# A change to a kernel

A Trainium2 kernel in raw Bass. Each change is traced through the code before it is run; then its result is given, and at the end why.

## The inputs

The reference program's inputs, by name, type and shape:

~~~text
L0_attn_x: float32 [1, 2048, 128]
L0_attn_Wq: float32 [16, 128, 64]
L0_attn_Wk: float32 [16, 128, 64]
L0_attn_Wv: float32 [16, 128, 64]
L0_attn_Wp: float32 [1024, 128]
L0_attn_bp: float32 [128]
L0_attn_rel_table: float32 [33, 16]
L0_ffn_w_gate: float32 [352, 128]
L0_ffn_w_up: float32 [352, 128]
L0_ffn_w_down: float32 [128, 352]
~~~

## The kernel

This version passes the check below. Parts that the changes do not touch are left out, as marked.

~~~python
from contextlib import ExitStack
import concourse.bass as bass
from concourse import mybir
F32 = mybir.dt.float32
F16 = mybir.dt.float16
BF16 = mybir.dt.bfloat16
I32 = mybir.dt.int32
ALU = mybir.AluOpType
ACT = mybir.ActivationFunctionType
AX = mybir.AxisListType
P = 128
T = 2048
C = 128
H = 16
D = 64
I = 352
BLOCK = 16
MAX_REL = 16
NT = T // P
NC4 = T // 512
NCH = T // 256
BAND = P + MAX_REL
VW = 2 * D + 2
BIG = 2.0 ** 100
MASK = -(2.0 ** 64)
LINE = 2 * P + MAX_REL
EPS = 1e-5
ROUND = 1.5 * 2.0 ** 22
GROUPS = []
# ... lines 30 to 33 left out
NG = len(GROUPS)
LAST_GROUP = [max(g for g in range(NG) if GROUPS[g][0] == c) for c in range(NCH)]
def group_columns(g):
    _, tiles = GROUPS[g]
    return tiles[-1][1] + tiles[-1][2]
# ... lines 39 to 49 left out
BANDED = [g for g in range(NG) if band_regions(g)]
def banded_through(g):
    return sum(1 for x in BANDED if x <= g)
def max_items(tiles):
    items = [([(i, 512 * n, 512, 0)], [4 * i + n]) for i in tiles for n in range((i + 1) // 4)]
    items += [([(i, 512 * ((i + 1) // 4), 384, 0)], [4 * i + (i + 1) // 4]) for i in tiles if i % 4 == 2]
    for keys in (256, 128):
        pair = [i for i in tiles if (i + 1) % 4 == keys // P]
        items.append(([(i, 512 * ((i + 1) // 4), keys, keys * n) for n, i in enumerate(pair)],
                      [4 * i + (i + 1) // 4 for i in pair]))
    return items
NM0 = len(max_items(range(NT // 2)))
MAX_ITEMS = max_items(range(NT // 2)) + max_items(range(NT // 2, NT))
NM = len(MAX_ITEMS)
FIRST_PARTS = ((0, 8), (8, 12), (12, 16))
FIRST_ITEMS, FIRST_ENDS = [], []
# ... lines 66 to 68 left out
NM_FIRST = len(FIRST_ITEMS)
assert NM % 2 == 0 and NM_FIRST % 2 == 0
def items_of(h):
    return MAX_ITEMS if h else FIRST_ITEMS
def part_ends(h):
    return (NM0, NM) if h else FIRST_ENDS
def tile_part(h, part):
    a, b = FIRST_PARTS[part] if h == 0 else (NT // 2 * part, NT // 2 * part + NT // 2)
    return slice(a, b)
def items_before(h, n):
    return NM_FIRST + NM * (h - 1) + n if h else n
def parts_before(h, part):
    return len(FIRST_PARTS) + 2 * (h - 1) + part if h else part
HI_LAG, LO_LAG, LAG = 1, 2, 4
NR = 4
MAX_AT = 2
SPLIT_SLOT = 6
QUANT_AT = {(1, 9): 0, (1, 12): 1, (1, 13): 2, (1, 16): 3, (1, 17): 4, (3, 9): 5, (3, 12): 6, (3, 13): 7, (3, 16): 8, (3, 17): 9,
            (7, 9): 10, (7, 16): 11, (9, 9): 12, (9, 16): 13, (11, 9): 14, (11, 16): 15, (13, 9): 16, (13, 12): 17, (13, 16): 18,
            (14, 9): 19}
ODD_USES = {1: ("proj", 1, 3), 2: ("mt", 0, 1), 7: ("tr", 0, 0), 9: ("proj", 2, 0), 11: ("mt", 1, 0), 12: ("tr", 0, 1),
            15: ("proj", 2, 1), 17: ("tr", 0, 2), 19: ("proj", 2, 2)}
EVEN_USES = {1: ("proj", 1, 3), 2: ("mt", 0, 1), 5: ("tr", -1, 3), 7: ("v", 2, 0), 9: ("proj", 2, 0), 10: ("mt", 1, 0),
             12: ("v", 2, 1), 14: ("v", 2, 2), 15: ("proj", 2, 1), 17: ("v", 2, 3), 19: ("proj", 2, 2)}
LAST_EVEN = {1: ("proj", 1, 3), 2: ("mt", 0, 1), 5: ("tr", -1, 3), 10: ("mt", 1, 0), 12: ("wt", 0, 0), 14: ("wt", 0, 1),
             17: ("wt", 0, 2)}
FIRST_HEAD = {0: ("proj", 1, 0), 1: ("proj", 1, 1), 2: ("proj", 1, 2), 3: ("mt", 0, 1), 4: ("proj", 1, 3), 7: ("v", 2, 0),
              9: ("mt", 0, 2), 11: ("proj", 2, 0), 12: ("v", 2, 1), 13: ("mt", 1, 0), 14: ("v", 2, 2), 15: ("proj", 2, 1),
              17: ("v", 2, 3), 19: ("proj", 2, 2)}
FIRST_ATTEND = (3, 4, 6, 8, 9, 11, 13, 15)
ITEM_COUNTS = [2, 1, 2, 1, 1, 2, 2, 2, 2, 3, 2, 2, 1, 2, 2, 2, 1, 2, 2, 2]
ITEMS_AT = [list(range(sum(ITEM_COUNTS[:k]), sum(ITEM_COUNTS[:k + 1]))) for k in range(NG)]
assert sum(ITEM_COUNTS) == NM
FIRST_COUNTS = [4, 4, 4, 0, 3, 3, 3, 4, 3] + [3] * 10 + [2]
assert sum(FIRST_COUNTS[:3]) == FIRST_ENDS[1] - FIRST_ENDS[0] and sum(FIRST_COUNTS[:9]) == NM_FIRST - FIRST_ENDS[0]
assert sum(FIRST_COUNTS[9:]) == sum(ITEM_COUNTS[:NG - MAX_AT])
def slot_items(u, heads):
    h, s = divmod(u, NG)
    if h == 0:
        a = sum(FIRST_COUNTS[:s]) + FIRST_ENDS[0]
        return [(0, n) if n < NM_FIRST else (1, n - NM_FIRST) for n in range(a, a + FIRST_COUNTS[s])]
    head = h if s < MAX_AT else h + 1
    return [(head, n) for n in ITEMS_AT[(s - MAX_AT) % NG]] if head < heads else []
LAST_FIRST_USE = ("mt", 0, 0)
def bank_use(u, heads=10 ** 9):
    h, s = divmod(u, NG)
    uses = FIRST_HEAD if h == 0 else LAST_EVEN if h == H - 2 else ODD_USES if h % 2 else EVEN_USES
    kind, dh, c = uses.get(s, (None, 0, 0))
    hh = h + dh
    if kind is None or hh < 0 or hh >= heads:
        return None
    return kind, hh, c
def use_before(u, heads):
    u -= 1
    while u >= 0 and not bank_use(u, heads):
        u -= 1
    return bank_use(u, heads) if u >= 0 else LAST_FIRST_USE
def layer_kernel(nc, x, wq, wk, wv, wp, bp, rel_table, w_gate, w_up, w_down, out):
    max_dram = nc.dram_tensor("max_scratch", (2, T), F16, kind="Internal").ap()
    band_dram = nc.dram_tensor("band_scratch", (2, H, LINE), F32, kind="Internal").ap()
    with ExitStack() as ctx:
        def sb(name, shape, dt=F32):
            return ctx.enter_context(nc.sbuf_tensor(name, shape, dt))
        def pb(name, cols):
            return ctx.enter_context(nc.psum_tensor(name, [P, cols], F32))
        def sem(name):
            return ctx.enter_context(nc.semaphore(name))
# ... lines 136 to 140 left out
        xt = sb("x_channels", [P, T])
# ... lines 142 to 149 left out
        x16 = sb("x_parts", [P, 2, T], F16)
# ... lines 151 to 162 left out
        on = sb("out_pair", [P, NT, P])
        mxp = sb("max_parts", [P, NT, 4])
# ... lines 165 to 179 left out
        wv16 = sb("wv_parts", [P, 2, H * D], F16)
# ... lines 181 to 183 left out
        wp_sb = sb("wp", [P, H // 2, C])
        bp_sb = sb("bp", [P, C])
# ... lines 186 to 203 left out
        s_x, s_w = units[:, 0:1], units[:, 4:5]
# ... lines 205 to 216 left out
        wq_all, wv_sb = pf[:, H * BAND:H * BAND + H * D], hf[:, 0:H * D]
        wk_all = vs[1][:].bitcast(F32)[:, 0:H * D]
        keys_in_sb = hf[:, H * D:H * D + H * BAND]
        band_rows = hf[:, 3400:3400 + 2 * LINE].rearrange("p (s j) -> p s j", s=2)
        v_bank = [st[1][:, 0:512], st[1][:, 512:1024], ov[:, 0:512], st[0][:, 512:1024]]
        top_bank = [st[0][:, 512:1024], st[1][:, 512:1024], st[0][:, 0:512]]
        TOPS = [(4, 5), (5, 8), (8, 9)]
        first_bank = [mx[:, 0:512], mx[:, 512:1024], ov[:, 0:512], misc[:, 0:512]]
        def ot(pair):
            v = vo[:].rearrange("p (q two) n -> p q (two n)", two=2)
            return v[:, bass.ds(pair, 1), 0:T].rearrange("p q n -> p (q n)")
        x_in = [sem(f"x_in{c}") for c in range(NC4)]
        w_in, wv_in, t_in, small_in = [sem("wq_in"), sem("wk_in")], sem("wv_in"), sem("t_in"), sem("small_in")
        table_in, consts = sem("table_in"), sem("consts")
        xt_ready, xt_done = sem("xt_ready"), sem("xt_done")
        stat_ready, top_ps, top_rd, bc_ps, scales_ready = (sem(n) for n in ("stat_ready", "top_ps", "top_rd", "bc_ps", "scales_ready"))
        band_ps, band_row, band_out, band_in = sem("band_ps"), sem("band_row"), sem("band_out"), sem("band_in")
        bmax_ready, xbp_ready = sem("bmax_ready"), sem("xbp_ready")
        keys_in, bkey_ready, band_done = sem("keys_in"), sem("bkey_ready"), sem("band_done")
        v_ready, v_hi, v_lo = sem("v_ready"), sem("v_hi"), sem("v_lo")
        units_ready, f_ready, all_scales = sem("units_ready"), sem("f_ready"), sem("all_scales")
        wv_high, wv_low, wv_units_ready, x_unit_ready = (sem(n) for n in ("wv_high", "wv_low", "wv_units_ready", "x_unit_ready"))
        wquant, wt_ready, wt_done = sem("wquant"), sem("wt_ready"), sem("wt_done")
        dve = sem("dve_chain")
        w_mul, w_high, w_low = sem("w_mul"), sem("w_high"), sem("w_low")
        w_place = sem("w_place")
        w_units_ready, x_high, x_low = sem("w_units_ready"), sem("x_high"), sem("x_low")
        w_loaded = [sem("w_loaded0"), sem("w_loaded1")]
        v_loaded = [sem("v_loaded0"), sem("v_loaded1")]
        proj_ready, qk_hi, qk_lo = sem("proj_ready"), sem("qk_hi_done"), sem("qk_lo_done")
        shuf = [sem(f"shuffled{c}") for c in range(2)]
        mx_filled, mx_reduced, m16_ready = sem("mx_filled"), sem("mx_reduced"), sem("m16_ready")
        mxt_ready = sem("mxt_ready")
# ... lines 250 to 262 left out
        def at(i, h, per, k):
            return i * (2 * per) + (h * per + k)
        def held(eng, value):
            if not isinstance(value, int):
                eng.compute_val(value)
            return value
        def load_w(sp, i, h):
            p = h % 2
            for n, w in enumerate((wq, wk)):
                src = w[bass.ds(i * 2 + h, 1), :, :].rearrange("o c d -> (o c) d")
                sp.dma_start(wqk[p][:, D * n:D * n + D], src).then_inc(w_loaded[p], 16)
        def shuffle_high(sp, h, half):
            p, cols = h % 2, slice(1024 * half, 1024 * half + 1024)
            both = ops[0:D, 2 + p:8:4, cols]
            sp.dma_start(both, t_hi[D:P, cols].rearrange("p (o n) -> p o n", o=1).to_broadcast([D, 2, 1024]))\
                .then_inc(shuf[half], 16)
            sp.dma_start(ma[p][0:D, cols], t_hi[0:D, cols]).then_inc(shuf[half], 16)
            sp.dma_start(ma[p][D:P, cols], t_hi[0:D, cols]).then_inc(shuf[half], 16)
        def shuffle_low(sp, h, half):
            p, cols = h % 2, slice(1024 * half, 1024 * half + 1024)
            sp.dma_start(sa[p][D:P, cols], t_lo[D:P, cols]).then_inc(shuf[half], 16)
            sp.dma_start(mb[p][0:D, cols], t_lo[0:D, cols]).then_inc(shuf[half], 16)
        def shuffle(sp, i, h, half):
            sp.wait_ge(qk_lo, at(i, h, NC4, 2 * half + 2))
            if h >= 2:
                sp.wait_ge(st_ready, at(i, h - 1, NG, 0))
            shuffle_high(sp, h, half)
            shuffle_low(sp, h, half)
        def write_max(sp, h, part):
            tiles = tile_part(h, part)
            n = tiles.stop - tiles.start
            sp.wait_ge(mt_done, parts_before(h, part) + 1)
            row = max_dram[h % 2, P * tiles.start:P * tiles.stop].rearrange("(t p) -> t p", p=P)
            sp.dma_start(row, m_rows[0:n, part, :]).then_inc(max_out[part], 16)
        def spread_max(sp, h, part):
            tiles = tile_part(h, part)
            cols = slice(P * tiles.start, P * tiles.stop)
            sp.wait_ge(max_out[part], 16 if part == 2 else 16 * (h + 1))
            if h:
                sp.wait_ge(st_ready, at(0, h - 1, NG, 1))
            row = max_dram[h % 2:h % 2 + 1, cols]
            sp.dma_start(mb[h % 2][D:P, cols], row.to_broadcast([D, cols.stop - cols.start])).then_inc(mb_done[part], 16)
        def load_v(sp, i, h):
            p = h % 2
            sp.wait_ge(v_lo, NC4 * (i + h // 2 + 1))
            if h >= 2:
                sp.wait_ge(pv_done, at(i, h - 1, NG, 0))
            pair = v16[:, NT * (h - p):NT * (h - p) + 2 * NT, :].rearrange("p (t two) w -> p t two w", two=2)
            sp.dma_start(vs[p][:].rearrange("p (t w) -> p t w", w=VW), pair[:, :, p, :]).then_inc(v_loaded[p], 16)
        def fetch(sp, i, h, more=True):
# ... lines 313 to 333 left out
        def misc_free(pe, i, event):
# ... lines 335 to 343 left out
            else:
                pe.wait_ge(tr_done, i * NC4 + ((h - 1) // 2 * NC4 + c + 1))
        def project(pe, i, h, c):
            p = h % 2
            cols = slice(512 * c, 512 * c + 512)
            if h == 0:
                pe.wait_ge(w_loaded[0], 32)
                pe.matmul(first_bank[c], wqk[0][:], xt[:, cols], start=True, stop=True).then_inc(proj_ready, 1)
                return
            pe.wait_ge(w_low, at(i, h, 1, 0))
            for n, (a, b) in enumerate(((0, 0), (0, 1), (1, 0))):
                last = pe.matmul(misc[:, 0:512], w16[:, p, a, :], x16[:, b, cols], start=(n == 0), stop=(n == 2))
            last.then_inc(proj_ready, 1)
        def project_v(pe, i, h, c, bank=None):
            bank = misc[:, 0:512] if bank is None else bank
            q = i + h // 2
            for n in range(4):
                t = slice((4 * c + n) * P, (4 * c + n) * P + P)
                for k, (a, b) in enumerate(((0, 0), (0, 1), (1, 0))):
                    last = pe.matmul(bank[:, P * n:P * n + P], x16[:, a, t], wv16[:, b, P * q:P * q + P],
                                     start=(k == 0), stop=(k == 2))
            last.then_inc(v_ready, 1)
        def max_fill(pe, i, h, n):
            p = h % 2
            segs, _ = items_of(h)[n]
            pe.wait_ge(shuf[0 if n < NM0 else 1], 80 * (h + 1))
            if h or n >= 2:
                pe.wait_ge(mx_reduced, items_before(h, n) - 1)
            bank = mx[:, 512 * (n % 2):512 * (n % 2) + 512]
            for t, key, keys, col in segs:
                end = (t + 1) * P
                own = key <= t * P < key + keys
                beside = not own and key <= t * P - MAX_REL < key + keys
                last = pe.matmul(bank[:, col:col + keys], ma[p][:, t * P:t * P + P], sa[p][:, key:key + keys],
                                 start=True, stop=not (own or beside))
                if own:
                    a = max(key, t * P - MAX_REL) if t else 0
                    b0 = a - (t * P - MAX_REL)
                    last = pe.matmul(bank[:, col + a - key:col + end - key], idb[:],
                                     bias_max[:, bass.ds(i * 2 + h, 1), b0:BAND].rearrange("p o n -> p (o n)"),
                                     start=False, stop=True)
                if beside:
                    a = t * P - MAX_REL
                    last = pe.matmul(bank[:, col + a - key:col + keys], idb[:],
                                     bias_max[:, bass.ds(i * 2 + h, 1), 0:MAX_REL].rearrange("p o n -> p (o n)"),
                                     start=False, stop=True)
            last.then_inc(mx_filled, 1)
        def turn_max(pe, i, h, part):
            tiles = tile_part(h, part)
            pe.wait_ge(m16_ready, parts_before(h, part) + 1)
            pe.matmul(misc[0:tiles.stop - tiles.start, 0:P], m16[:, tiles], id16[:], start=True, stop=True).then_inc(mt_ready, 1)
# ... lines 395 to 437 left out
        def turn_out(pe, i, h, c):
            pe.wait_ge(norm_done, at(i, h, NCH, 2 * c + 2))
            for n in range(4):
                last = pe.transpose(misc[:, P * n:P * n + P], on[:, 4 * c + n, :], id32[:])
            last.then_inc(tr_ready, 1)
        def qk_high(act, i, h, c):
            act.wait_ge(proj_ready, at(i, h, NC4, c + 1))
            if h:
                act.wait_ge(shuf[c // 2], i * 160 + 80 * h)
            act.activation(t_hi[:, 512 * c:512 * c + 512], misc[:, 0:512] if h else first_bank[c], ACT.Copy,
                           scale=s_p if h else s_q).then_inc(qk_hi, 1)
        V_SCALE = 2.0 ** -15 / C
        def v_high(act, i, h, c, bank=None):
            bank = misc[:, 0:512] if bank is None else bank
            q = i + h // 2
            act.wait_ge(v_ready, NC4 * q + c + 1)
            n = 2 * (NT * q + 4 * c)
            act.activation(v16[:, n:n + 8, 0:D], bank.rearrange("p (n d) -> p n d", d=D), ACT.Copy, scale=V_SCALE).then_inc(v_hi, 1)
        def v_low(v, i, h, c, bank=None):
            bank = misc[:, 0:512] if bank is None else bank
            q = i + h // 2
            v.wait_ge(v_hi, NC4 * q + c + 1)
            n = 2 * (NT * q + 4 * c)
            v.scalar_tensor_tensor(v16[:, n:n + 8, D + 1:2 * D + 1], bank.rearrange("p (n d) -> p n d", d=D), V_SCALE,
                                   v16[:, n:n + 8, 0:D], ALU.mult, ALU.subtract).then_inc(v_lo, 1)
        def keep_max(v, i, h, part):
            tiles = tile_part(h, part)
            n = tiles.stop - tiles.start
            v.wait_ge(mt_ready, parts_before(h, part) + 1)
            if h:
                v.wait_ge(max_out[part], 16 * h)
            v.tensor_copy(m_rows[0:n, part, :], misc[0:n, 0:P]).then_inc(mt_done, 1)
        def keep_out(v, i, h, c):
            v.wait_ge(tr_ready, i * NC4 + ((h - 1) // 2 * NC4 + c + 1))
            v.tensor_copy(ot(i + (h - 1) // 2)[:, 512 * c:512 * c + 512], misc[:, 0:512]).then_inc(tr_done, 1)
# ... lines 473 to 484 left out
        def exps(act, i, h, g):
            if g in BANDED:
                act.wait_ge(band_done, at(i, h, len(BANDED), banded_through(g)))
            else:
                act.wait_ge(st_ready, at(i, h, NG, g + 1))
            if h or g >= NR:
                act.wait_ge(lo_done, at(i, h, NG, g - NR + 1))
            n = group_columns(g)
            act.activation(pr[:, g % NR, 0:n], st[g % 2][:, 0:n], ACT.Exp, scale=exp_scale).then_inc(exp_done, 1)
        def prob_high(act, i, h, g):
            act.wait_ge(exp_done, at(i, h, NG, g + 1))
            if h or g >= 4:
                act.wait_ge(pv_done, at(i, h, NG, g - 3))
            n = group_columns(g)
            act.activation(ph[g % 4][:, 0:n], pr[:, g % NR, 0:n], ACT.Copy).then_inc(hi_done, 1)
        def split_w(pool, i, h):
            p = h % 2
            w16_free = held(pool, at(i, h - 2, NC4, NC4)) if h >= 2 else 0
            mul = held(pool, at(i, h, 1, 0))
            last = held(pool, at(i, h - 1, 1, 0)) if h >= 2 else 0
            pool.wait_ge(w_loaded[p], i * 32 + (h // 2 + 1) * 32)
            if h >= 2:
                pool.wait_ge(w_low, last)
                pool.wait_ge(proj_ready, w16_free)
            pool.tensor_tensor(w_scaled[:], wqk[p][:], w_units[:], ALU.mult).then_inc(w_mul, 1)
            pool.tensor_tensor(w16[:, p, 0, :], wqk[p][:], w_units[:], ALU.mult).then_inc(w_high, 1)
            pool.wait_ge(w_mul, mul)
            pool.wait_ge(w_high, mul)
            pool.tensor_tensor(w16[:, p, 1, :], w_scaled[:], w16[:, p, 0, :], ALU.subtract).then_inc(w_low, 1)
        def prob_low(pool, i, h, g):
            pool.wait_ge(hi_done, at(i, h, NG, g + 1))
            n = group_columns(g)
            pool.tensor_tensor(pl[g % 4][:, 0:n], pr[:, g % NR, 0:n], ph[g % 4][:, 0:n], ALU.subtract).then_inc(lo_done, 1)
        def qk_low(v, i, h, c):
            v.wait_ge(qk_hi, at(i, h, NC4, c + 1))
            cols = slice(512 * c, 512 * c + 512)
            v.scalar_tensor_tensor(t_lo[:, cols], misc[:, 0:512] if h else first_bank[c], s_p if h else s_q, t_hi[:, cols], ALU.mult, ALU.subtract)\
                .then_inc(qk_lo, 1)
        def max_reduce(v, i, h, n):
            segs, outs = items_of(h)[n]
            v.wait_ge(mx_filled, items_before(h, n) + 1)
            keys, a = segs[0][2], 512 * (n % 2)
            flat = mxp[:].rearrange("p t n -> p (t n)")
            if len(segs) == 1:
                dst, src = flat[:, outs[0]:outs[0] + 1], mx[:, a:a + keys]
            else:
                dst = flat[:, outs[0]:outs[1] + 1:outs[1] - outs[0]]
                src = mx[:, a:a + 2 * keys].rearrange("p (s k) -> p s k", k=keys)
            v.tensor_reduce(dst, src, AX.X, ALU.max).then_inc(mx_reduced, 1)
        def max_combine(v, i, h, part):
            rows = tile_part(h, part)
            v.wait_ge(mx_reduced, items_before(h, part_ends(h)[part]))
            v.tensor_reduce(mxt[:, rows], mxp[:, rows, :], AX.X, ALU.max).then_inc(mxt_ready, 1)
            v.wait_ge(mxt_ready, parts_before(h, part) + 1)
            if h:
                v.wait_ge(mt_ready, parts_before(h - 1, 2 if h == 1 and part else part) + 1)
            v.tensor_scalar(m16[:, rows], mxt[:, rows], 2.0 ** -21, None, ALU.mult, ALU.max, accum_out=mx_top[:]).then_inc(m16_ready, 1)
        def normalise(v, i, h, c):
            v.wait_ge(pv_done, at(i, h, NG, LAST_GROUP[c] + 1))
# ... lines 544 to 553 left out
        def lagged(u, lag):
            return divmod(u - lag, NG)
# ... lines 556 to 601 left out
        def quantise(v, n):
            half, step = divmod(n, 5)
            part, step = half % 2, 5 * (half // 2) + step
            a, b = ((0, 6 * C), (6 * C, 6 * C + I))[part]
            if n == 0:
                v.wait_ge(t_in, 16 * 7)
            else:
                v.wait_ge(wquant, n)
            fp4_step(v, wraw[:, a:b], wraw[:, a:b], wraw[:, a:b], wb, a, b, step).then_inc(wquant, 1)
# ... lines 611 to 619 left out
        def keep_weights(act, i, h, n):
            act.wait_ge(wt_ready, n + 1)
            if n < 2:
                act.activation(wgu[:, I * n:I * n + I], misc[:, 0:I], ACT.Copy).then_inc(wt_done, 1)
            else:
                act.activation(wd[:, 0:2, :].rearrange("p k c -> p (k c)"), misc[:, 0:2 * C], ACT.Copy)
                act.activation(wd[0:rest, 2, :], misc[0:rest, 2 * C:3 * C], ACT.Copy).then_inc(wt_done, 1)
        rest = I - 2 * P
        def attend_bank(c):
            return bank_b if c == 1 else bank_a
        def attend(pe, c, first, end):
            bank = attend_bank(c)
            if first == 0:
                if c < 2:
                    pe.wait_ge(mx_reduced, items_before(H, 0))
                else:
                    pe.wait_ge(xn_rd, c - 1 if c == 2 else c)
            for k in range(first, end):
                pe.wait_ge(tr_done, NC4 * k + c + 1)
                for t in range(4):
                    a = 512 * c + P * t
                    pe.matmul(bank[:, P * t:P * t + P], ot(k)[:, a:a + P], wp_sb[:, k, :], start=(k == t == 0), stop=False,
                              skip_group_check=True)
            if end == H // 2:
                if c == 0:
                    pe.wait_ge(xbp_ready, 1)
                for t in range(4):
                    last = pe.matmul(bank[:, P * t:P * t + P], id32[:], xb[:, 4 * c + t, :], start=False, stop=True,
                                     skip_group_check=True)
                last.then_inc(att_ready, 1)
        def bank_b_free(pe, x_kept, hid_kept):
            if x_kept:
                pe.wait_ge(xqt_rd, x_kept)
            if hid_kept:
                pe.wait_ge(hqt_rd, hid_kept)
# ... lines 655 to 665 left out
        def keep_x(act, c):
            act.wait_ge(xqt_ps, c + 1)
            if c > 1:
                act.wait_ge(gu_ps, 4 * (c - 1))
            act.activation(xqt[c % 2], bank_b if c else misc[:, 0:512], ACT.Copy).then_inc(xqt_rd, 1)
        def gate_up(pe, c, t):
            b = st[t % 2]
# ... lines 673 to 683 left out
        def silu(act, c, t):
            act.wait_ge(gu_ps, 4 * c + t + 1)
            if c:
                act.wait_ge(ha_rd, 2 * c - 1 + t // 2)
            act.activation(hid[:, I * t:I * t + I], st[t % 2][:, 0:I], ACT.Silu).then_inc(silu_rd, 1)
        n_links = [0]
        def link(v, ins):
            n_links[0] += 1
            ins.then_inc(dve, 1)
            v.wait_ge(dve, n_links[0])
        def stats(v, c, bank, ready, s):
            v.wait_ge(ready, c + 1)
            for n in range(4):
                last = v.bn_stats(bn[:, s + n, :], bank[:, P * n:P * n + P])
            link(v, last)
            for n in range(4):
                last = v.bn_aggr(mv[:, s + n, :], bn[:, s + n, :])
            last.then_inc(var_rd, 1)
        def stats_x(v, c):
            stats(v, c, attend_bank(c), att_ready, 0)
        def stats_z(v, c):
            stats(v, c, ov, z_ps, 4)
        def root(act, b, s):
            act.wait_ge(var_rd, b + 1)
            if b == 0:
                act.wait_ge(consts, EPS_SET)
            act.activation(ve[:, s:s + 4], mv[:, s:s + 4, 1], ACT.Sqrt, bias=floor[:, 1:2]).then_inc(std_rd, 1)
        def centre(v, b, s):
            v.wait_ge(std_rd, b + 1)
            link(v, v.reciprocal(rstd[:, s:s + 4], ve[:, s:s + 4]))
            v.scalar_tensor_tensor(shift[:, s:s + 4], mv[:, s:s + 4, 0], -1.0, rstd[:, s:s + 4], ALU.mult, ALU.mult).then_inc(shift_rd, 1)
        def norm_x(act, b, c):
            act.wait_ge(shift_rd, b + 1)
            for t in range(4):
                last = act.activation(xb[:, 4 * c + t, :], attend_bank(c)[:, P * t:P * t + P], ACT.Identity, bias=shift[:, t:t + 1],
                                      scale=rstd[:, t:t + 1])
            last.then_inc(xn_rd, 1)
        def norm_z(act, b, c):
            act.wait_ge(shift_rd, b + 1)
            if c > 1:
                act.wait_ge(out_sems[c - 2], 16)
            for t in range(4):
                last = act.activation(y_out[c % 2][:, P * t:P * t + P], ov[:, P * t:P * t + P], ACT.Identity,
                                      bias=shift[:, 4 + t:5 + t], scale=rstd[:, 4 + t:5 + t])
            last.then_inc(zn_rd, 1)
        def magic_add(v, a, b):
            return v.scalar_tensor_tensor(a, b, ROUND, a, ALU.add, ALU.add)
        def magic_sub(v, a, b):
            return v.scalar_tensor_tensor(a, a, ROUND, b, ALU.subtract, ALU.subtract)
        def scale_x(v, c):
            x1 = xb[:, 4 * c:4 * c + 4, :].rearrange("p t c -> p (t c)")
            v.wait_ge(xn_rd, c + 1)
            link(v, fp4_scale_step(v, x1, xmax[:], None, None, 4 * C, 0))
            v.sem_inc(xmax_rd, 1)
            link(v, fp4_inverse(v, xmax[:], xinv))
            link(v, v.reciprocal(xinv, xinv))
            fp4_divide(v, x1, xa, xinv, 4 * C).then_inc(xa_rd, 1)
        def clamp_x(act, c):
            act.wait_ge(xa_rd, c + 1)
            if c == 0:
                act.wait_ge(consts, FLOOR_SET)
            act.activation(xbb, xa, ACT.Abs, scale=2.0 ** 22).then_inc(x_abs, 1)
            act.wait_ge(x_abs, c + 1)
            act.activation(xbb, xbb, ACT.Relu, bias=floor[:, 0:1]).then_inc(x_clamp, 1)
        def round_x(v, c):
            v.wait_ge(x_clamp, c + 1)
            link(v, magic_add(v, xa, xbb))
            link(v, magic_sub(v, xa, xbb))
            if c:
                v.wait_ge(xqt_ps, c)
            v.wait_ge(xscale_rd, c + 1)
            fp4_multiply(v, xa, xq, xscale[:], 4 * C).then_inc(xq_rd, 1)
        def gated(v, c, t):
            v.wait_ge(silu_rd, 4 * c + t + 1)
            h = hid[:, I * t:I * t + I]
            v.tensor_tensor(h, h, st[t % 2][:, 512:512 + I], ALU.mult).then_inc(hid_rd, 1)
        def hid_scales(v, c, k):
            v.wait_ge(hid_rd, 4 * c + 2 * k + 2)
            if c:
                v.wait_ge(hq_rd, 2 * c - 1 + k)
            link(v, fp4_scale_step(v, tile_pair(hid, k), half_scale(amax, k), None, None, NH, 0))
            link(v, fp4_inverse(v, half_scale(amax, k), half_scale(qinv, k)))
            v.reciprocal(half_scale(qinv, k), half_scale(qinv, k)).then_inc(hscale_rd, 1)
        def factor_x(pool, c):
            pool.wait_ge(xmax_rd, c + 1)
            if c:
                pool.wait_ge(xq_rd, c)
            pool.tensor_scalar(xscale[:], xmax[:], 1.0 / 6.0, 1e-12, ALU.mult, ALU.max).then_inc(xscale_rd, 1)
        def divide_hid(pool, c, k):
            pool.wait_ge(hscale_rd, 2 * c + k + 1)
            fp4_divide(pool, tile_pair(hid, k), tile_pair(qa, k), half_scale(qinv, k), NH).then_inc(ha_rd, 1)
            pool.tensor_scalar(half_scale(qscale, k), half_scale(amax, k), 1.0 / 6.0, 1e-12, ALU.mult, ALU.max)\
                .then_inc(hfactor_rd, 1)
        def scale_hid(eng, c, k, done):
            eng.wait_ge(hr_rd, 2 * c + k + 1)
            eng.wait_ge(hfactor_rd, 2 * c + k + 1)
            if c:
                eng.wait_ge(hqt_ps, 4 * (c - 1) + 2 * k + 2)
            fp4_multiply(eng, tile_pair(qa, k), tile_pair(hq, k), half_scale(qscale, k), NH).then_inc(done, 1)
        def clamp_hid(act, c, k):
            act.wait_ge(ha_rd, 2 * c + k + 1)
            act.activation(tile_pair(qb, k), tile_pair(qa, k), ACT.Abs, scale=2.0 ** 22).then_inc(h_abs, 1)
            act.wait_ge(h_abs, 2 * c + k + 1)
            act.activation(tile_pair(qb, k), tile_pair(qb, k), ACT.Relu, bias=floor[:, 0:1]).then_inc(h_clamp, 1)
        def round_hid(v, c, k):
            v.wait_ge(h_clamp, 2 * c + k + 1)
            link(v, magic_add(v, tile_pair(qa, k), tile_pair(qb, k)))
            magic_sub(v, tile_pair(qa, k), tile_pair(qb, k)).then_inc(hr_rd, 1)
# ... lines 792 to 808 left out
        def keep_hid(act, c, t):
            bank = bank_b if t % 2 else misc
            act.wait_ge(hqt_ps, 4 * c + t + 1)
            if c:
                act.wait_ge(z_ps, c)
            act.activation(hqt[:, t, :], bank[:, 0:3 * P], ACT.Copy).then_inc(hqt_rd, 1)
        def project_down(pe, c, t):
            if t == 0 and c:
# ... lines 817 to 841 left out
        def steps(engine, eng):
            for u in range(H * NG):
                slot(engine, eng, 0, u, begin=0, end=H * NG)
                beside_heads(engine, eng, u)
# ... lines 846 to 855 left out
        def blocks(t, n):
            return t[:, 0:n].rearrange("p (b e) -> p b e", e=BLOCK)
        def wide(t, n):
            return t.rearrange("p (b o) -> p b o", o=1).to_broadcast([P, n // BLOCK, BLOCK])
        def fp4_scale_step(v, src, most, scale, inverse, n, step):
            if step == 0:
                return v.tensor_reduce(most, blocks(src, n), AX.X, ALU.max, apply_absolute_value=True)
            if step == 1:
                return v.tensor_scalar(scale, most, 1.0 / 6.0, 1e-12, ALU.mult, ALU.max)
            if step == 2:
                return v.reciprocal(most, scale)
            return v.tensor_scalar(inverse, most, 1.0 - 2.0 ** -22, None, ALU.mult)
        def fp4_inverse(v, most, divisor):
            return v.tensor_scalar(divisor, most, (1.0 + 2.0 ** -22) / 6.0, 1e-12 * (1.0 + 2.0 ** -22), ALU.mult, ALU.max)
        def fp4_divide(eng, src, a, inverse, n):
            return eng.tensor_tensor(blocks(a, n), blocks(src, n), wide(inverse, n), ALU.mult)
        def fp4_round_step(v, a, b, n, step):
            a, b = a[:, 0:n], b[:, 0:n]
            if step == 0:
                return v.tensor_scalar(b.bitcast(I32), a.bitcast(I32), 0x7F800000, None, ALU.bitwise_and)
            if step == 1:
                return v.tensor_scalar(b, b, 1.0, 1.5 * 2.0 ** 22, ALU.max, ALU.mult)
            return v.tensor_tensor(a, a, b, ALU.add if step == 2 else ALU.subtract)
        def fp4_multiply(eng, a, dst, scale, n):
            return eng.tensor_tensor(blocks(dst, n), blocks(a, n), wide(scale, n), ALU.mult)
        NH = 2 * I
        def tile_pair(t, k):
            return t[:, NH * k:NH * k + NH]
        def half_scale(t, k):
            return t[:, NH // BLOCK * k:NH // BLOCK * (k + 1)]
        STATS = [NC4 + 2, NC4 + 4, NC4 + 5]
        def find_top(pe, r):
            a, b = TOPS[r]
            if r == 0:
                pe.wait_ge(consts, PICK_SET)
            if r == 2:
                pe.wait_ge(xt_done, NC4)
            pe.wait_ge(stat_ready, STATS[r])
            pe.matmul(top_bank[r][0:b - a, 0:P], stat[:, a:b], id32[:], start=True, stop=True).then_inc(top_ps, 1)
        def spread_tops(pe, r):
            n = TOPS[r][1] - TOPS[r][0]
            pe.wait_ge(top_rd, r + 1)
            pe.matmul(top_bank[r][:, 0:n], ones[0:n, :], top_diag[0:n, 0:n] if n > 1 else top_row[0:1, :],
                      start=True, stop=True).then_inc(bc_ps, 1)
        def largest(v, r):
            n = TOPS[r][1] - TOPS[r][0]
            v.wait_ge(top_ps, r + 1)
            if n > 1:
                link(v, v.tensor_reduce(top_row[0:n], top_bank[r][0:n, 0:P], AX.X, ALU.max))
                v.tensor_scalar(top_diag[0:n, 0:n], id32[0:n, 0:n], top_row[0:n], None, ALU.mult).then_inc(top_rd, 1)
            else:
                v.tensor_reduce(top_row[0:1], top_bank[r][0:1, 0:P], AX.X, ALU.max).then_inc(top_rd, 1)
        def spread_top(r):
            return top_bank[r][:, 0:TOPS[r][1] - TOPS[r][0]]
        STAT_SET, PICK_SET, IDS_SET, ROWS_SET, MAX_SET, V_SET, FLOOR_SET, EPS_SET = 2, 7, 12, 10, 13, 17, 18, 19
# ... lines 911 to 913 left out
        def _(sp):
            for c in range(NC4):
                tokens = x[0, 512 * c:512 * c + 512].rearrange("(t p) c -> p t c", p=P)
                sp.dma_start(xb[:, 4 * c:4 * c + 4, :], tokens).then_inc(x_in[c], 16)
            load_w(sp, 0, 0)
            for n, (dst, w) in enumerate(((wq_all, wq), (wk_all, wk))):
                sp.dma_start(dst, w.rearrange("h c d -> (h c d)").rearrange("(p n) -> p n", p=P)).then_inc(w_in[n], 16)
            sp.wait_ge(band_row, 2)
            sp.dma_start(band_dram.rearrange("s h j -> h s j"), band_rows[0:H]).then_inc(band_out, 16)
            sp.dma_start(wv_sb.rearrange("c (h d) -> c h d", h=H), wv.rearrange("h c d -> c h d")).then_inc(wv_in, 16)
            load_w(sp, 0, 1)
            sp.wait_ge(band_out, 16)
            for s, dst, done in ((1, bands_in.rearrange("p (h c) -> p h c", h=H), band_in), (0, keys_in_sb.rearrange("p (h c) -> p h c", h=H), keys_in)):
                line = bass.AP(tensor=band_dram.tensor, offset=s * H * LINE, ap=[[1, P], [LINE, H], [1, BAND]])
                sp.dma_start(dst, line).then_inc(done, 16)
            for half in range(2):
                sp.wait_ge(qk_hi, 2 * half + 2)
                shuffle_high(sp, 0, half)
                sp.wait_ge(qk_lo, 2 * half + 2)
                shuffle_low(sp, 0, half)
            write_max(sp, 0, 0)
            spread_max(sp, 0, 0)
            load_v(sp, 0, 0)
            fetch(sp, 0, 1)
            sp.wait_ge(w_place, 1)
# ... lines 939 to 954 left out
        def _(pool):
# ... lines 956 to 976 left out
            pool.memset(mxp[:], -BIG).then_inc(consts, 1)
            for p in range(2):
                pool.wait_ge(consts, MAX_SET + p)
                pool.memset(sc[p][D:P, :], -(2.0 ** 15)).then_inc(consts, 1)
            pool.wait_ge(consts, MAX_SET + 2)
            pool.memset(v16[:, :, D:D + 1], 1.0).then_inc(consts, 1)
            pool.memset(v16[:, :, VW - 1:VW], 0.0).then_inc(consts, 1)
            pool.memset(floor[:, 0:1], -ROUND).then_inc(consts, 1)
            pool.memset(floor[:, 1:2], EPS).then_inc(consts, 1)
            pool.wait_ge(w_units_ready, 1)
            split_w(pool, 0, 1)
            pool.wait_ge(xt_ready, NC4)
            pool.wait_ge(small_in, 32)
            pool.tensor_tensor(xb[:], xb[:], bp_sb[:].rearrange("p (o c) -> p o c", o=1).to_broadcast([P, NT, C]),
                               ALU.add).then_inc(xbp_ready, 1)
            pool.wait_ge(proj_ready, NC4)
            pool.wait_ge(x_low, 1)
            pool.memset(wraw, 0.0).then_inc(w_place, 1)
            steps("pool", pool)
# ... lines 996 to 1013 left out
            divide_hid(pool, 3, 0)
            divide_hid(pool, 3, 1)
            scale_hid(pool, 3, 0, hq_rd)
        @block.scalar
        def _(act):
            act.dma_start(table[0:2 * MAX_REL + 1, :], rel_table).then_inc(table_in, 16)
            for c in range(NC4):
                act.wait_ge(xt_ready, c + 1)
                act.activation(xt[:, 512 * c:512 * c + 512], st[c % 2][:, 0:512], ACT.Copy).then_inc(xt_done, 1)
            act.dma_start(bp_sb[:], bp.rearrange("(o c) -> o c", o=1).to_broadcast([P, C])).then_inc(small_in, 16)
            act.dma_start(wp_sb[:], wp.rearrange("(q p) c -> p q c", p=P)).then_inc(small_in, 16)
            act.wait_ge(x_unit_ready, 1)
            act.wait_ge(xt_done, NC4)
            act.activation(x16[:, 0, :], xt[:], ACT.Copy, scale=s_x).then_inc(x_high, 1)
            act.wait_ge(scales_ready, 1)
            for c in range(NC4):
                qk_high(act, 0, 0, c)
            act.wait_ge(wv_units_ready, 1)
            act.activation(wv16[:, 0, :], wv_sb, ACT.Copy, scale=s_w).then_inc(wv_high, 1)
            act.wait_ge(f_ready, 1)
            act.wait_ge(band_in, 16)
            turned = bands_in.rearrange("p (h c) -> p h c", h=H)[:, :, ::-1]
            act.activation(bias_max[:], turned, ACT.Copy, scale=f_scale).then_inc(bmax_ready, 1)
            act.wait_ge(keys_in, 16)
            turned = keys_in_sb.rearrange("p (h c) -> p h c", h=H)[:, :, ::-1]
            act.activation(bias_keys[:], turned, ACT.Copy, scale=f_scale).then_inc(bkey_ready, 1)
            for c in range(NC4):
                if c == 0:
                    act.wait_ge(consts, V_SET)
                v_high(act, 0, 0, c, v_bank[c])
            act.wait_ge(all_scales, 1)
            act.reg_load(exp_scale, k8[0:1, 1:2].bitcast(I32))
            steps("act", act)
            root(act, 0, 0)
            norm_x(act, 0, 0)
            clamp_x(act, 0)
# ... lines 1050 to 1112 left out
        def _(pe):
# ... lines 1114 to 1117 left out
            for c in range(NC4):
                pe.wait_ge(x_in[c], 16)
                if c >= 2:
                    pe.wait_ge(xt_done, c - 1)
                for n in range(4):
                    last = pe.transpose(st[c % 2][:, P * n:P * n + P], xb[:, 4 * c + n, :], id32[:])
                last.then_inc(xt_ready, 1)
            pe.wait_ge(band_row, 2)
            find_top(pe, 0)
            pe.wait_ge(xt_done, 1)
            project(pe, 0, 0, 0)
            spread_tops(pe, 0)
            for c in range(1, NC4):
                pe.wait_ge(xt_done, c + 1)
                project(pe, 0, 0, c)
            find_top(pe, 1)
            spread_tops(pe, 1)
            find_top(pe, 2)
            spread_tops(pe, 2)
            pe.wait_ge(consts, IDS_SET)
            pe.wait_ge(bmax_ready, 1)
            pe.wait_ge(qk_lo, NC4)
            for n in range(FIRST_ENDS[0]):
                max_fill(pe, 0, 0, n)
            turn_max(pe, 0, 0, 0)
            pe.wait_ge(x_low, 1)
            pe.wait_ge(wv_low, 1)
            for c in range(NC4):
                project_v(pe, 0, 0, c, v_bank[c])
            steps("pe", pe)
            attend(pe, 1, 0, 3)
            attend(pe, 1, 3, 6)
            attend(pe, 1, 6, 8)
            attend(pe, 2, 0, 3)
            attend(pe, 2, 3, 6)
            turn_x(pe, 0)
            weigh(pe, 0, H - 1, NG - 4)
            weigh(pe, 0, H - 1, NG - 3)
# ... lines 1156 to 1215 left out
        def _(v):
# ... lines 1217 to 1245 left out
            link(v, v.tensor_scalar(floor, tops[:, 3:4], 2.0 / C, 1.0 / C, ALU.mult, ALU.max))
            link(v, v.scalar_tensor_tensor(bound, tops[:, 1:3], top_x, floor.to_broadcast([P, 2]), ALU.mult, ALU.max))
            link(v, v.reciprocal(inv, bound))
            link(v, v.tensor_scalar(s_q[0:D], inv[0:D, 0:1], 2.0 ** 15 / C, None, ALU.mult))
            link(v, v.tensor_scalar(s_q[D:P], inv[D:P, 1:2], 2.0 ** 15 / C, None, ALU.mult))
            v.sem_inc(scales_ready, 1)
            link(v, v.scalar_tensor_tensor(f_scale, inv[:, 0:1], D ** 0.5 * (2.0 ** 15 / C) ** 2, inv[:, 1:2],
                                        ALU.mult, ALU.mult))
            v.sem_inc(f_ready, 1)
            qk_low(v, 0, 0, 0)
            qk_low(v, 0, 0, 1)
            v.wait_ge(wv_in, 16)
            v.tensor_reduce(stat[:, 8:9], wv_sb, AX.X, ALU.max, apply_absolute_value=True).then_inc(stat_ready, 1)
            largest(v, 2)
            qk_low(v, 0, 0, 2)
            qk_low(v, 0, 0, 3)
            v.wait_ge(bc_ps, 3)
            link(v, v.tensor_scalar(top_v, spread_top(2), 1e-30, None, ALU.max))
            link(v, v.reciprocal(units[:, 4:5], top_v))
            link(v, v.tensor_scalar(units[:, 4:5], units[:, 4:5], 2.0 ** 15, None, ALU.mult))
            v.sem_inc(wv_units_ready, 1)
            v.wait_ge(x_high, 1)
            v.scalar_tensor_tensor(x16[:, 1, :], xt[:], s_x, x16[:, 0, :], ALU.mult, ALU.subtract).then_inc(x_low, 1)
            link(v, v.reciprocal(units[:, 1:4], tops[:, 1:4]))
            link(v, v.tensor_scalar(units[:, 1:4], units[:, 1:4], 2.0 ** 15, None, ALU.mult))
            for n in range(2):
                link(v, v.tensor_scalar(w_units[:, D * n:D * n + D], pick[:, 0:1].to_broadcast([P, D]), 0.0, units[:, n + 1:n + 2],
                                     ALU.mult, ALU.add))
                link(v, v.scalar_tensor_tensor(s_p[D * n:D * n + D], tops[D * n:D * n + D, n + 1:n + 2], 2.0 ** -30,
                                            tops[D * n:D * n + D, 0:1], ALU.mult, ALU.mult))
            link(v, v.tensor_tensor(s_p, s_p, s_q, ALU.mult))
            v.sem_inc(w_units_ready, 1)
            v.wait_ge(wv_high, 1)
            v.scalar_tensor_tensor(wv16[:, 1, :], wv_sb, s_w, wv16[:, 0, :], ALU.mult, ALU.subtract).then_inc(wv_low, 1)
            link(v, v.scalar_tensor_tensor(e_scale, bound[:, 0:1], D ** -0.5 * (C / 2.0 ** 15) ** 2, bound[:, 1:2],
                                        ALU.mult, ALU.mult))
            link(v, v.scalar_tensor_tensor(un_v, top_x, C / 2.0 ** 15, top_v, ALU.mult, ALU.mult))
            v.sem_inc(all_scales, 1)
            v.wait_ge(consts, V_SET)
            for n in range(FIRST_ENDS[0]):
                max_reduce(v, 0, 0, n)
            max_combine(v, 0, 0, 0)
            keep_max(v, 0, 0, 0)
            for c in range(NC4):
                v_low(v, 0, 0, c, v_bank[c])
            v.wait_ge(bkey_ready, 1)
            steps("dve", v)
            centre(v, 0, 0)
            scale_x(v, 0)
            stats_x(v, 1)
            centre(v, 1, 0)
            round_x(v, 0)
            scale_x(v, 1)
            round_x(v, 1)
# ... lines 1300 to 1350 left out
_INS = ['L0_attn_x', 'L0_attn_Wq', 'L0_attn_Wk', 'L0_attn_Wv', 'L0_attn_Wp', 'L0_attn_bp', 'L0_attn_rel_table',
        'L0_ffn_w_gate', 'L0_ffn_w_up', 'L0_ffn_w_down']
_OUTS = [((1, T, C), 'float32')]
def kernel(**inputs):
# ... lines 1355 to 1360 left out
    for name in _INS:
        a = _np.ascontiguousarray(inputs[name])
        arrays[f"in_{name}_dram"] = a
        args.append(nc.dram_tensor(f"in_{name}_dram", a.shape, _mybir.dt.from_np(a.dtype), kind="ExternalInput").ap())
    for i, (shape, dtype) in enumerate(_OUTS):
        dt = _mybir.dt.from_np(_np.dtype(dtype))
        args.append(nc.dram_tensor(f"out_{i}_dram", shape, dt, kind="ExternalOutput").ap())
# ... lines 1368 to 1372 left out
~~~

## The check

Each version is built for the chip and then run in the instruction-level simulator with its race detector on. The run must end, and the outputs must be finite and agree with the reference within bounds. A version can fail by a data race, a semaphore race, a deadlock, NaN or inf, wrong values, a read of memory that it has not written, or a refusal by the build. The simulator fills memory that was never written with NaN and refuses most reads of bytes that still belong to an earlier tile. The race detector takes semaphore waits and drains, with what follows from them, as order. Queue order serves between TensorE's matmuls and transposes, except in the row-tile case below; on another engine it does not order a compute instruction's write after an earlier compute instruction's read, whatever the distance. It also counts as data races, when nothing orders them, two engines on one PSUM bank and 32-partition quadrant, reads included; two matmuls from different row tiles of one tiling mode into one bank and quadrant; and two Pool instructions in which different Q7 cores both read or both write the same 16 partitions, the cores being counted from each operand's start partition. A wait on an engine's compute instruction covers its earlier compute instructions. Most reads of SBUF or PSUM bytes last written under another tensor's name are refused, padding included.

## Change 1, to the kernel above

~~~diff
--- before.py
+++ after.py
@@ -92,20 +92,22 @@
              12: ("v", 2, 1), 14: ("v", 2, 2), 15: ("proj", 2, 1), 17: ("v", 2, 3), 19: ("proj", 2, 2)}
 LAST_EVEN = {1: ("proj", 1, 3), 2: ("mt", 0, 1), 5: ("tr", -1, 3), 10: ("mt", 1, 0), 12: ("wt", 0, 0), 14: ("wt", 0, 1),
              17: ("wt", 0, 2)}
-FIRST_HEAD = {0: ("proj", 1, 0), 1: ("proj", 1, 1), 2: ("proj", 1, 2), 3: ("mt", 0, 1), 4: ("proj", 1, 3), 7: ("v", 2, 0),
-              9: ("mt", 0, 2), 11: ("proj", 2, 0), 12: ("v", 2, 1), 13: ("mt", 1, 0), 14: ("v", 2, 2), 15: ("proj", 2, 1),
+FIRST_HEAD = {0: ("proj", 1, 0), 1: ("proj", 1, 1), 2: ("mt", 0, 1), 3: ("proj", 1, 2), 4: ("proj", 1, 3), 7: ("v", 2, 0),
+              8: ("mt", 0, 2), 11: ("proj", 2, 0), 12: ("v", 2, 1), 13: ("mt", 1, 0), 14: ("v", 2, 2), 15: ("proj", 2, 1),
               17: ("v", 2, 3), 19: ("proj", 2, 2)}
 FIRST_ATTEND = (3, 4, 6, 8, 9, 11, 13, 15)
 ITEM_COUNTS = [2, 1, 2, 1, 1, 2, 2, 2, 2, 3, 2, 2, 1, 2, 2, 2, 1, 2, 2, 2]
 ITEMS_AT = [list(range(sum(ITEM_COUNTS[:k]), sum(ITEM_COUNTS[:k + 1]))) for k in range(NG)]
 assert sum(ITEM_COUNTS) == NM
-FIRST_COUNTS = [4, 4, 4, 0, 3, 3, 3, 4, 3] + [3] * 10 + [2]
-assert sum(FIRST_COUNTS[:3]) == FIRST_ENDS[1] - FIRST_ENDS[0] and sum(FIRST_COUNTS[:9]) == NM_FIRST - FIRST_ENDS[0]
-assert sum(FIRST_COUNTS[9:]) == sum(ITEM_COUNTS[:NG - MAX_AT])
+IN_FRONT = 6
+FIRST_COUNTS = [3, 3, 3, 2, 3, 3, 3, 2, 3, 2, 3, 3, 2, 3, 3, 3, 2, 3, 3, 2]
+assert sum(FIRST_COUNTS[:2]) + IN_FRONT == FIRST_ENDS[1] - FIRST_ENDS[0]
+assert sum(FIRST_COUNTS[:8]) + IN_FRONT == NM_FIRST - FIRST_ENDS[0]
+assert sum(FIRST_COUNTS[8:]) == sum(ITEM_COUNTS[:NG - MAX_AT])
 def slot_items(u, heads):
     h, s = divmod(u, NG)
     if h == 0:
-        a = sum(FIRST_COUNTS[:s]) + FIRST_ENDS[0]
+        a = sum(FIRST_COUNTS[:s]) + FIRST_ENDS[0] + IN_FRONT
         return [(0, n) if n < NM_FIRST else (1, n - NM_FIRST) for n in range(a, a + FIRST_COUNTS[s])]
     head = h if s < MAX_AT else h + 1
     return [(head, n) for n in ITEMS_AT[(s - MAX_AT) % NG]] if head < heads else []
@@ -237,6 +239,7 @@
         units_ready, f_ready, all_scales = sem("units_ready"), sem("f_ready"), sem("all_scales")
         wv_high, wv_low, wv_units_ready, x_unit_ready = (sem(n) for n in ("wv_high", "wv_low", "wv_units_ready", "x_unit_ready"))
         wquant, wt_ready, wt_done = sem("wquant"), sem("wt_ready"), sem("wt_done")
+        x_scaled, wv_scaled = sem("x_scaled"), sem("wv_scaled")
         dve = sem("dve_chain")
         w_mul, w_high, w_low = sem("w_mul"), sem("w_high"), sem("w_low")
         w_place = sem("w_place")
@@ -921,11 +924,11 @@
             sp.wait_ge(band_row, 2)
             sp.dma_start(band_dram.rearrange("s h j -> h s j"), band_rows[0:H]).then_inc(band_out, 16)
             sp.dma_start(wv_sb.rearrange("c (h d) -> c h d", h=H), wv.rearrange("h c d -> c h d")).then_inc(wv_in, 16)
-            load_w(sp, 0, 1)
             sp.wait_ge(band_out, 16)
             for s, dst, done in ((1, bands_in.rearrange("p (h c) -> p h c", h=H), band_in), (0, keys_in_sb.rearrange("p (h c) -> p h c", h=H), keys_in)):
                 line = bass.AP(tensor=band_dram.tensor, offset=s * H * LINE, ap=[[1, P], [LINE, H], [1, BAND]])
                 sp.dma_start(dst, line).then_inc(done, 16)
+            load_w(sp, 0, 1)
             for half in range(2):
                 sp.wait_ge(qk_hi, 2 * half + 2)
                 shuffle_high(sp, 0, half)
@@ -983,6 +986,20 @@
             pool.memset(v16[:, :, VW - 1:VW], 0.0).then_inc(consts, 1)
             pool.memset(floor[:, 0:1], -ROUND).then_inc(consts, 1)
             pool.memset(floor[:, 1:2], EPS).then_inc(consts, 1)
+            scaled = on[:].rearrange("p t n -> p (t n)")
+            pool.wait_ge(x_unit_ready, 1)
+            pool.wait_ge(xt_done, NC4)
+            pool.tensor_scalar(scaled, xt[:], s_x, None, ALU.mult).then_inc(x_scaled, 1)
+            pool.wait_ge(x_scaled, 1)
+            pool.wait_ge(x_high, 1)
+            pool.wait_ge(f_ready, 1)
+            pool.tensor_tensor(x16[:, 1, :], scaled, x16[:, 0, :], ALU.subtract).then_inc(x_low, 1)
+            pool.wait_ge(wv_units_ready, 1)
+            pool.wait_ge(x_low, 1)
+            pool.tensor_scalar(scaled[:, 0:H * D], wv_sb, s_w, None, ALU.mult).then_inc(wv_scaled, 1)
+            pool.wait_ge(wv_scaled, 1)
+            pool.wait_ge(wv_high, 1)
+            pool.tensor_tensor(wv16[:, 1, :], scaled[:, 0:H * D], wv16[:, 0, :], ALU.subtract).then_inc(wv_low, 1)
             pool.wait_ge(w_units_ready, 1)
             split_w(pool, 0, 1)
             pool.wait_ge(xt_ready, NC4)
@@ -1020,23 +1037,23 @@
             for c in range(NC4):
                 act.wait_ge(xt_ready, c + 1)
                 act.activation(xt[:, 512 * c:512 * c + 512], st[c % 2][:, 0:512], ACT.Copy).then_inc(xt_done, 1)
-            act.dma_start(bp_sb[:], bp.rearrange("(o c) -> o c", o=1).to_broadcast([P, C])).then_inc(small_in, 16)
-            act.dma_start(wp_sb[:], wp.rearrange("(q p) c -> p q c", p=P)).then_inc(small_in, 16)
             act.wait_ge(x_unit_ready, 1)
             act.wait_ge(xt_done, NC4)
             act.activation(x16[:, 0, :], xt[:], ACT.Copy, scale=s_x).then_inc(x_high, 1)
             act.wait_ge(scales_ready, 1)
             for c in range(NC4):
                 qk_high(act, 0, 0, c)
-            act.wait_ge(wv_units_ready, 1)
-            act.activation(wv16[:, 0, :], wv_sb, ACT.Copy, scale=s_w).then_inc(wv_high, 1)
             act.wait_ge(f_ready, 1)
             act.wait_ge(band_in, 16)
             turned = bands_in.rearrange("p (h c) -> p h c", h=H)[:, :, ::-1]
             act.activation(bias_max[:], turned, ACT.Copy, scale=f_scale).then_inc(bmax_ready, 1)
+            act.wait_ge(wv_units_ready, 1)
+            act.activation(wv16[:, 0, :], wv_sb, ACT.Copy, scale=s_w).then_inc(wv_high, 1)
             act.wait_ge(keys_in, 16)
             turned = keys_in_sb.rearrange("p (h c) -> p h c", h=H)[:, :, ::-1]
             act.activation(bias_keys[:], turned, ACT.Copy, scale=f_scale).then_inc(bkey_ready, 1)
+            act.dma_start(bp_sb[:], bp.rearrange("(o c) -> o c", o=1).to_broadcast([P, C])).then_inc(small_in, 16)
+            act.dma_start(wp_sb[:], wp.rearrange("(q p) c -> p q c", p=P)).then_inc(small_in, 16)
             for c in range(NC4):
                 if c == 0:
                     act.wait_ge(consts, V_SET)
@@ -1124,26 +1141,31 @@
                 last.then_inc(xt_ready, 1)
             pe.wait_ge(band_row, 2)
             find_top(pe, 0)
-            pe.wait_ge(xt_done, 1)
-            project(pe, 0, 0, 0)
             spread_tops(pe, 0)
-            for c in range(1, NC4):
+            for c in range(NC4):
                 pe.wait_ge(xt_done, c + 1)
                 project(pe, 0, 0, c)
-            find_top(pe, 1)
-            spread_tops(pe, 1)
+                if c == 1:
+                    find_top(pe, 1)
+                    spread_tops(pe, 1)
             find_top(pe, 2)
             spread_tops(pe, 2)
             pe.wait_ge(consts, IDS_SET)
             pe.wait_ge(bmax_ready, 1)
             pe.wait_ge(qk_lo, NC4)
-            for n in range(FIRST_ENDS[0]):
+            for n in range(FIRST_ENDS[0] + 2):
                 max_fill(pe, 0, 0, n)
             turn_max(pe, 0, 0, 0)
             pe.wait_ge(x_low, 1)
             pe.wait_ge(wv_low, 1)
-            for c in range(NC4):
-                project_v(pe, 0, 0, c, v_bank[c])
+            project_v(pe, 0, 0, 0, v_bank[0])
+            max_fill(pe, 0, 0, FIRST_ENDS[0] + 2)
+            max_fill(pe, 0, 0, FIRST_ENDS[0] + 3)
+            project_v(pe, 0, 0, 1, v_bank[1])
+            max_fill(pe, 0, 0, FIRST_ENDS[0] + 4)
+            project_v(pe, 0, 0, 2, v_bank[2])
+            max_fill(pe, 0, 0, FIRST_ENDS[0] + 5)
+            project_v(pe, 0, 0, 3, v_bank[3])
             steps("pe", pe)
             attend(pe, 1, 0, 3)
             attend(pe, 1, 3, 6)
@@ -1264,8 +1286,6 @@
             link(v, v.reciprocal(units[:, 4:5], top_v))
             link(v, v.tensor_scalar(units[:, 4:5], units[:, 4:5], 2.0 ** 15, None, ALU.mult))
             v.sem_inc(wv_units_ready, 1)
-            v.wait_ge(x_high, 1)
-            v.scalar_tensor_tensor(x16[:, 1, :], xt[:], s_x, x16[:, 0, :], ALU.mult, ALU.subtract).then_inc(x_low, 1)
             link(v, v.reciprocal(units[:, 1:4], tops[:, 1:4]))
             link(v, v.tensor_scalar(units[:, 1:4], units[:, 1:4], 2.0 ** 15, None, ALU.mult))
             for n in range(2):
@@ -1275,19 +1295,25 @@
                                             tops[D * n:D * n + D, 0:1], ALU.mult, ALU.mult))
             link(v, v.tensor_tensor(s_p, s_p, s_q, ALU.mult))
             v.sem_inc(w_units_ready, 1)
-            v.wait_ge(wv_high, 1)
-            v.scalar_tensor_tensor(wv16[:, 1, :], wv_sb, s_w, wv16[:, 0, :], ALU.mult, ALU.subtract).then_inc(wv_low, 1)
+            for n in range(FIRST_ENDS[0]):
+                max_reduce(v, 0, 0, n)
+            max_combine(v, 0, 0, 0)
+            max_reduce(v, 0, 0, FIRST_ENDS[0])
+            keep_max(v, 0, 0, 0)
             link(v, v.scalar_tensor_tensor(e_scale, bound[:, 0:1], D ** -0.5 * (C / 2.0 ** 15) ** 2, bound[:, 1:2],
                                         ALU.mult, ALU.mult))
             link(v, v.scalar_tensor_tensor(un_v, top_x, C / 2.0 ** 15, top_v, ALU.mult, ALU.mult))
             v.sem_inc(all_scales, 1)
+            max_reduce(v, 0, 0, FIRST_ENDS[0] + 1)
             v.wait_ge(consts, V_SET)
-            for n in range(FIRST_ENDS[0]):
-                max_reduce(v, 0, 0, n)
-            max_combine(v, 0, 0, 0)
-            keep_max(v, 0, 0, 0)
-            for c in range(NC4):
-                v_low(v, 0, 0, c, v_bank[c])
+            v_low(v, 0, 0, 0, v_bank[0])
+            max_reduce(v, 0, 0, FIRST_ENDS[0] + 2)
+            max_reduce(v, 0, 0, FIRST_ENDS[0] + 3)
+            v_low(v, 0, 0, 1, v_bank[1])
+            max_reduce(v, 0, 0, FIRST_ENDS[0] + 4)
+            v_low(v, 0, 0, 2, v_bank[2])
+            max_reduce(v, 0, 0, FIRST_ENDS[0] + 5)
+            v_low(v, 0, 0, 3, v_bank[3])
             v.wait_ge(bkey_ready, 1)
             steps("dve", v)
             centre(v, 0, 0)
~~~

### Trace

1. Hunks in order.
 - `FIRST_HEAD` moves "mt" for part 1 from slot 3 to 2, "proj 1,2" from 2 to 3, and "mt" for part 2 from 9 to 8.
 - `FIRST_COUNTS` and `slot_items` get `IN_FRONT = 6`.
 - Semaphores `x_scaled` and `wv_scaled` are added.
 - SP issues `load_w(sp, 0, 1)` after the band reads.
 - Pool computes the low parts of `x16` and `wv16` through `scaled`, a view of `on`.
 - ACT moves the `wv16` high part after `bias_max`, and the `bp_sb` and `wp_sb` loads later.
 - PE reorders the projections and top steps, and mixes six part-1 max items with `project_v`.
 - DVE loses both low-part subtractions, starts its max items earlier, and has `wait_ge(consts, V_SET)` moved behind them.

2. Item counts. Tiles 0..7 give 6 full items, 2 of 384 keys, 1 pair of 256 and 1 pair of 128, so NM0 = 10. Tiles 8..11 give 9+1+1+1 = 12, and tiles 12..15 give 13+1+1+1 = 16, so NM_FIRST = 38. The new counts give 3+3+6 = 12 and 22+6 = 28 = 12+16. Slots 8..19 hold 32, and `ITEM_COUNTS` sums to 36, less its last 4, also 32. Slot 0 starts at 10+6 = 16, just after PE and DVE issue 10..15. All three asserts hold.

3. Does the earlier "mt" meet unfinished items? Part 1 now ends at the end of slot 1 and its turn is at slot 2. Part 2 ends at slot 7, with its turn at 8. Both keep the old distance of one slot. `slot`, `fetch` and `misc_free` are left out, so the exact placing of the combine is not shown. Head 1's first item is at slot 8, and its projections for half 0 are at slots 0 and 1. Its item 10 comes around slot 12, with projections at 3 and 4. No printed line conflicts.

4. Can PE and DVE block each other at the front? Fill 11 needs `mx_reduced` >= 10, and DVE has done 0..9 before the combine. `turn_max` waits for `m16_ready` 1, which comes from the combine. DVE then reduces item 10, which is already filled, and `keep_max` waits for `mt_ready` 1. Fill 12 needs 11 reductions, and fill 13 needs 12; item 11 is reduced before `v_low` 0. Fill 14 needs 13, and fill 15 needs 14; items 12 and 13 are reduced before `v_low` 1. There is no cycle.

5. Projection reorder. `find_top(1)` after c = 1 needs `stat_ready` 8. DVE reaches `qk_low` only after the scales; `qk_low` 0 and 1 need two projections, already issued. `find_top(2)` needs count 9, issued after those two. Projections 2 and 3 do not depend on it. This closes without a cycle. Between `find_top(0)` and `spread_tops(0)` the wait on `top_rd` protects the bank from overwrite.

6. Do the V banks lose protection now that `x_low` comes from Pool? `v_bank[1]` is `top_bank[1]`, and `v_bank[3]` is `top_bank[0]`; DVE reads both. Pool waits for `f_ready` before the x subtraction, and for `wv_units_ready` before the wv work. The latter follows the DVE read of `spread_top(2)`. PE waits for `wv_low` before any `project_v`, so the reads are ordered. `ov` and `misc` as first banks are covered by PE's `qk_lo` >= 4.

7. The Pool path. The multiply writes 2048 fp32 columns of `on`, whose free size is 16*128 = 2048. `pool.wait_ge(x_scaled, 1)` orders the read after it. `x_high` orders the other input. The second use of `scaled` waits for `x_low` 1, closing the overwrite after read. `wv_scaled` and `wv_high` do the same for wv. All operands are in SBUF; the Trainium skill's GPSIMD page bars only PSUM here. The mixed fp32 and fp16 subtraction has the form of the one in `split_w`. Later writes of `on` in `normalise` wait for `pv_done`, which PE raises after its wait for `wv_low`.

8. The moved DMAs. `small_in` is needed by Pool only after `split_w`. ACT reaches the loads through `f_ready`, `band_in`, `wv_units_ready` and `keys_in`, none raised by Pool in a printed line. `w_loaded[1]` comes later on SP but waits on nothing Pool does after. The `s_p` scale for head 1 is reached through `w_units_ready`, `w_low` and `proj_ready`. These close.

9. Which accesses did the moved `v.wait_ge(consts, V_SET)` cover? V_SET = 17. Counting backwards from Pool's code: `floor` writes are 19 and 18, the two `v16` memsets are 17 and 16, and the `sc` memsets are 15 and 14. The line `pool.memset(mxp[:], -BIG).then_inc(consts, 1)` is therefore number 13 = MAX_SET. This agrees with the following wait on `MAX_SET + 0`.

10. `mxp` is also written by DVE: `v.tensor_reduce(dst, src, AX.X, ALU.max)` has `dst` in a flattened view of `mxp`. Before the change the wait for 17 preceded the first such write. Now items 0..9, the combine, and items 10 and 11 all come before it. Is another order present?

11. Item 0 waits for `mx_filled` >= 1. PE's `max_fill` 0 follows `pe.wait_ge(consts, IDS_SET)`, and IDS_SET is 12. That covers Pool through its twelfth increment, one short of the `mxp` memset. PE's other waits right after that one are `bmax_ready` and `qk_lo`, raised by ACT and DVE. `shuf[0]` >= 80 is raised by DMAs SP issues after `qk_hi` and `qk_lo`. ACT before `bias_max` waits for `xt_ready`, `x_unit_ready`, `xt_done`, `scales_ready`, `proj_ready`, `f_ready` and `band_in`; none is printed as coming from Pool.

12. Could the new `x_low` on Pool supply the order, since Pool raises it after the memset? PE waits for `x_low` only after fills 0..11 and `turn_max`. It therefore orders item 12 onward, not items 0..11. DVE no longer waits for anything from Pool between the scales and item 0. Part of the DVE start is left out, but no printed DVE wait reaches 13 before item 0.

13. The consequence covers two pairs: Pool's memset against DVE's column writes of `mxp`, and Pool's memset against the combine's read `mxp[:, rows, :]`. That read includes columns no item writes, such as tile 0's columns 1..3, which need -BIG. In time the memset is probably long finished, so values would likely be right. The detector asks for an order, and the printed waits give none.

14. Other users of later constants: `v_high` keeps its V_SET wait on ACT, and DVE takes V_SET before `v_low` 0. The `sc` memsets precede Pool's `wv_low`, which PE awaits before `steps`. They close.

15. Ranking: the `mxp` memset against `max_reduce` item 0 is first, short by one count of `consts`. Counts, bank reuse and the Pool arithmetic close. The reservation is the left-out start of the DVE block, which could hold a wait reaching 13. The forecast is a data race on `max_parts`.

Verdict before the run: it fails with a data race (chance of passing: 27 in 100).

### Result

The version failed with a data race.

~~~text
RaceCondition: Single-core race (core 0)
WRITE(max_parts) without proper synchronization with prior op WRITE(max_parts) which is Pool instruction #19, but this WRITE is only synchronized with Pool instructions through #18.
Prior Instruction I-587 :  PL Memset out=[dt.float32@max_parts_set:[[64, 128], [1, 64]]] mode=Const constant=4051697664  update:S[consts]++1
Current Instruction I-17575 : DVE TensorReduce wait:S[mx_filled]>=1 out=[dt.float32@max_parts_set+12:[[64, 128], [1, 1]]] in=[dt.float32@max_scores_set:[[1024, 128], [1, 512]]] op=AluOpType.max axis=AxisListType.X  update:S[mx_reduced]++1
~~~

## Trying a fix

Steps 9 to 12 found this. Step 9's memset, the thirteenth `consts` increment, is the message's prior write, Pool #19. The current write is `max_reduce` 0 on DVE, which waits `mx_filled` >= 1 and is ordered through #18. DVE must wait for `MAX_SET` before item 0.

~~~diff
--- before.py
+++ after.py
@@ -1296,4 +1296,5 @@
             link(v, v.tensor_tensor(s_p, s_p, s_q, ALU.mult))
             v.sem_inc(w_units_ready, 1)
+            v.wait_ge(consts, MAX_SET)
             for n in range(FIRST_ENDS[0]):
                 max_reduce(v, 0, 0, n)
~~~

The wait for 13 orders the `mxp` memset before every column write and the combine's read. Pool raises it before its new waits, so no cycle arises, and its fourteenth increment follows its own wait for 13. `V_SET` still guards `v_low`. The open risk is a second fault behind this one: the placing of combines and `misc` uses in the left-out slot code, or tensors sharing memory with `on`. Chance of passing: 77 in 100.

The patched version passed the check.

The run confirms that the wait for 13 gives the missing order and that the check finds no further fault behind it; the patched version was not run on a chip. It cures the fault with no more order than needed: the DVE's first items give up only their overlap with Pool's setup through that memset. Raising PE's wait from `IDS_SET` to `MAX_SET` would reach item 0 through `mx_filled`, but would hold the fills too.

## Why change 1 failed

By the check, writes by two engines to the same bytes need an order that follows from semaphore waits or drains. Before the change `v.wait_ge(consts, V_SET)` stood before the item loop, and 17 covers the memset.

The Trainium skill's overview says that unsynced concurrent access to the same memory is a real hazard. On a chip a late memset could erase maxima, or the combine could read unset columns; a pass by timing stays possible.

The trace in hindsight. The forecast of the trace was right. Steps 9 to 12 decided it, and the first pair in step 13 is the one reported.

Step 1 is inexact in "mixes six part-1 max items with `project_v`": fills 10 and 11 come before `turn_max`, and only fills 12 to 15 stand between the `project_v` calls.

Step 3 is off by one in "Its item 10 comes around slot 12": head 1 gets 3, 2, 3 and 3 items in slots 8 to 11, so item 10 is in slot 11. Its projections at 3 and 4 still come earlier.

Steps 3 and 15 rested on left-out lines. The first result settles step 15's doubt: the unprinted DVE start holds no wait that covers the memset. The pass of the patched version bears out step 3's finding of no conflict. Step 13's "values would likely be right" is a guess.

To carry over. When a consumer is moved ahead of a wait on a shared setup counter, count the producer's increments back to the buffer's initialising write and check that at least one remaining wait path to each use, directly or through other engines, reaches that number.
